# Start-up loads of the edge arrays (sources, targets, weights), the constant fills, and the semaphores that order them

A Trainium2 kernel in raw Bass, reviewed for correctness before it was run.

## The reference

~~~python
import numpy as np
import jax
import jax.numpy as jnp
def _softmax(x, axis=-1):
    return jax.nn.softmax(x, axis=axis)
def _gelu(x):
    return jax.nn.gelu(x, approximate=True)
def _silu(x):
    return jax.nn.silu(x)
def _sigmoid(x):
    return jax.nn.sigmoid(x)
def _layernorm(x, axis=-1, eps=1e-05):
    m = jnp.mean(x, axis=axis, keepdims=True)
    v = jnp.var(x, axis=axis, keepdims=True)
    return (x - m) / jnp.sqrt(v + eps)
def _scatter_add(tgt, idx, src, axis=0):
    return tgt.at[idx].add(src)
def _segment_sum(src, seg, n):
    return jax.ops.segment_sum(src, seg, n)
kernel_name = 'mk_gnn_ffn_d1_gnn_r32_29fac0'
def setup_inputs(seed: int=0):
    np.random.seed(seed)
    _w = jnp.asarray
    def _rec_inputs():
        import jax
        import jax.numpy as jnp
        _gk = jax.random.key(seed)
        x = -0.0002117 + 1 * jax.random.normal(jax.random.fold_in(_gk, 1), (3125, 256), jnp.float32)
        src = jax.random.randint(jax.random.fold_in(_gk, 2), (50000,), 0, 3125, jnp.int32)
        dst = jax.random.randint(jax.random.fold_in(_gk, 3), (50000,), 0, 3125, jnp.int32)
        _o = jnp.argsort(dst, stable=True)
        src = src[_o]
        dst = dst[_o]
        edge_weight = jax.random.uniform(jax.random.fold_in(_gk, 12), (50000,), jnp.float32, 0.0, 1)
        return (x, src, dst, edge_weight)
    x, src, dst, edge_weight = _rec_inputs()
    def _L0_gnn_setup():
        import jax, jax.numpy as jnp
        import numpy as np
        N_NODES = 3125
        N_EDGES = 100000
        IN_FEATS = 256
        OUT_FEATS = 256
        key = jax.random.key(seed)
        k1, k2, k3, k4, k5, k6 = jax.random.split(key, 6)
        features = jax.random.normal(k1, (N_NODES, IN_FEATS), dtype=jnp.float32)
        edge_src = jax.random.randint(k2, (N_EDGES,), 0, N_NODES, dtype=jnp.int64)
        edge_dst = jnp.sort(jax.random.randint(k3, (N_EDGES,), 0, N_NODES, dtype=jnp.int64))
        edge_weight = jax.random.uniform(k4, (N_EDGES,), dtype=jnp.float32)
        bound = 1.0 / np.sqrt(IN_FEATS)
        W = jax.random.uniform(k5, (OUT_FEATS, IN_FEATS), dtype=jnp.float32, minval=-bound, maxval=bound)
        b = jax.random.uniform(k6, (OUT_FEATS,), dtype=jnp.float32, minval=-bound, maxval=bound)
        return {'features': features, 'edge_src': edge_src, 'edge_dst': edge_dst, 'edge_weight': edge_weight, 'W': W, 'b': b}
    _L0_gnn_all = _L0_gnn_setup()
    _L0_gnn_in = {k: v for k, v in _L0_gnn_all.items() if k in ('W', 'b')}
    del _L0_gnn_all
    def _L0_ffn_setup():
        import jax, jax.numpy as jnp
        import numpy as np
        B, A = (128, 8)
        IN, OUT = (256, 256)
        SH1, SH2 = (256, 128)
        EH1, EH2 = (128, 64)
        E, TOPK = (4, 2)
        def _shared_mlp(x, W1, b1, W2, b2, W3, b3):
            h = jax.nn.relu(x @ W1 + b1)
            h = jax.nn.relu(h @ W2 + b2)
            return h @ W3 + b3
        def _experts_mlp(x, eW1, eb1, eW2, eb2, eW3, eb3):
            h = jax.nn.relu(jnp.einsum('baf,efh->ebah', x, eW1) + eb1[:, None, None, :])
            h = jax.nn.relu(jnp.einsum('ebah,ehg->ebag', h, eW2) + eb2[:, None, None, :])
            o = jnp.einsum('ebag,ego->ebao', h, eW3) + eb3[:, None, None, :]
            return jnp.moveaxis(o, 0, -1)
        key = jax.random.key(seed)
        ks = jax.random.split(key, 16)
        s = 0.05
        return {'x': jax.random.normal(ks[0], (B, A, IN), jnp.float32), 'sW1': jax.random.normal(ks[1], (IN, SH1), jnp.float32) * s, 'sb1': jnp.zeros((SH1,), jnp.float32), 'sW2': jax.random.normal(ks[2], (SH1, SH2), jnp.float32) * s, 'sb2': jnp.zeros((SH2,), jnp.float32), 'sW3': jax.random.normal(ks[3], (SH2, OUT), jnp.float32) * s, 'sb3': jnp.zeros((OUT,), jnp.float32), 'eW1': jax.random.normal(ks[4], (E, IN, EH1), jnp.float32) * s, 'eb1': jnp.zeros((E, EH1), jnp.float32), 'eW2': jax.random.normal(ks[5], (E, EH1, EH2), jnp.float32) * s, 'eb2': jnp.zeros((E, EH2), jnp.float32), 'eW3': jax.random.normal(ks[6], (E, EH2, OUT), jnp.float32) * s, 'eb3': jnp.zeros((E, OUT), jnp.float32), 'gW': jax.random.normal(ks[7], (IN, E), jnp.float32) * s, 'gb': jnp.zeros((E,), jnp.float32)}
    _L0_ffn_all = _L0_ffn_setup()
    _L0_ffn_in = {k: v for k, v in _L0_ffn_all.items() if k in ('sW1', 'sb1', 'sW2', 'sb2', 'sW3', 'sb3', 'eW1', 'eb1', 'eW2', 'eb2', 'eW3', 'eb3', 'gW', 'gb')}
    del _L0_ffn_all
    return {'x': x, 'src': src, 'dst': dst, 'edge_weight': edge_weight, 'L0_gnn_W': _L0_gnn_in['W'], 'L0_gnn_b': _L0_gnn_in['b'], 'L0_ffn_sW1': _L0_ffn_in['sW1'], 'L0_ffn_sb1': _L0_ffn_in['sb1'], 'L0_ffn_sW2': _L0_ffn_in['sW2'], 'L0_ffn_sb2': _L0_ffn_in['sb2'], 'L0_ffn_sW3': _L0_ffn_in['sW3'], 'L0_ffn_sb3': _L0_ffn_in['sb3'], 'L0_ffn_eW1': _L0_ffn_in['eW1'], 'L0_ffn_eb1': _L0_ffn_in['eb1'], 'L0_ffn_eW2': _L0_ffn_in['eW2'], 'L0_ffn_eb2': _L0_ffn_in['eb2'], 'L0_ffn_eW3': _L0_ffn_in['eW3'], 'L0_ffn_eb3': _L0_ffn_in['eb3'], 'L0_ffn_gW': _L0_ffn_in['gW'], 'L0_ffn_gb': _L0_ffn_in['gb']}
def reference(x, src, dst, edge_weight, L0_gnn_W, L0_gnn_b, L0_ffn_sW1, L0_ffn_sb1, L0_ffn_sW2, L0_ffn_sb2, L0_ffn_sW3, L0_ffn_sb3, L0_ffn_eW1, L0_ffn_eb1, L0_ffn_eW2, L0_ffn_eb2, L0_ffn_eW3, L0_ffn_eb3, L0_ffn_gW, L0_ffn_gb):
    import jax
    import jax.numpy as jnp
    def _L0_gnn_ref(features, edge_src, edge_dst, edge_weight, W, b):
        import jax, jax.numpy as jnp
        import numpy as np
        N_NODES = 3125
        N_EDGES = 100000
        IN_FEATS = 256
        OUT_FEATS = 256
        msgs = features[edge_src] * edge_weight[:, None]
        agg = jax.ops.segment_sum(msgs, edge_dst, num_segments=N_NODES, indices_are_sorted=True)
        return jnp.einsum('ni,oi->no', agg, W) + b
    def _L0_ffn_ref(x, sW1, sb1, sW2, sb2, sW3, sb3, eW1, eb1, eW2, eb2, eW3, eb3, gW, gb):
        import jax, jax.numpy as jnp
        import numpy as np
        B, A = (128, 8)
        IN, OUT = (256, 256)
        SH1, SH2 = (256, 128)
        EH1, EH2 = (128, 64)
        E, TOPK = (4, 2)
        def _shared_mlp(x, W1, b1, W2, b2, W3, b3):
            h = jax.nn.relu(x @ W1 + b1)
            h = jax.nn.relu(h @ W2 + b2)
            return h @ W3 + b3
        def _experts_mlp(x, eW1, eb1, eW2, eb2, eW3, eb3):
            h = jax.nn.relu(jnp.einsum('baf,efh->ebah', x, eW1) + eb1[:, None, None, :])
            h = jax.nn.relu(jnp.einsum('ebah,ehg->ebag', h, eW2) + eb2[:, None, None, :])
            o = jnp.einsum('ebag,ego->ebao', h, eW3) + eb3[:, None, None, :]
            return jnp.moveaxis(o, 0, -1)
        all_out = _experts_mlp(x, eW1, eb1, eW2, eb2, eW3, eb3)
        shared = _shared_mlp(x, sW1, sb1, sW2, sb2, sW3, sb3)
        gates = jax.nn.softmax(x @ gW + gb, axis=-1)
        topv, topi = jax.lax.top_k(gates, TOPK)
        topw = jax.nn.softmax(topv, axis=-1)
        sel = jnp.take_along_axis(all_out, topi[:, :, None, :], axis=-1)
        gated = jnp.sum(sel * topw[:, :, None, :], axis=-1)
        return shared + gated
    x = x + _L0_gnn_ref(_layernorm(x, axis=-1), src, dst, edge_weight, L0_gnn_W, L0_gnn_b)
    x = x + _L0_ffn_ref(_layernorm(x, axis=-1)[None], L0_ffn_sW1, L0_ffn_sb1, L0_ffn_sW2, L0_ffn_sb2, L0_ffn_sW3, L0_ffn_sb3, L0_ffn_eW1, L0_ffn_eb1, L0_ffn_eW2, L0_ffn_eb2, L0_ffn_eW3, L0_ffn_eb3, L0_ffn_gW, L0_ffn_gb)[0]
    return x
_drawn_inputs = setup_inputs
def setup_inputs(seed=0):
    import zlib
    import numpy as np
    out = dict(_drawn_inputs(seed))
    spreads = {'L0_ffn_sb1': (0.0, 0.671),
     'L0_ffn_sb2': (0.0, 0.318),
     'L0_ffn_sb3': (0.0, 0.1),
     'L0_ffn_eb1': (0.0, 0.8),
     'L0_ffn_eb2': (0.0, 0.794),
     'L0_ffn_eb3': (0.0, 0.1),
     'L0_ffn_gb': (0.0, 0.615)}
    factors = {}
    for name, (base, spread) in spreads.items():
        noise = np.random.default_rng([zlib.crc32(name.encode()), seed]).standard_normal(out[name].shape)
        drawn = base * np.exp(spread * noise) if base else spread * noise
        out[name] = jnp.asarray(drawn.astype(out[name].dtype))
    for name, factor in factors.items():
        out[name] = (out[name] * factor).astype(out[name].dtype)
    return out
~~~

## The kernel before

This version passed the check below.

Parts that the change does not touch are left out, as marked.

~~~python
from contextlib import ExitStack
import concourse.bass as bass
from concourse import mybir
P = 128
F32 = mybir.dt.float32
BF16 = mybir.dt.bfloat16
I32 = mybir.dt.int32
ALU = mybir.AluOpType
ACT = mybir.ActivationFunctionType
AX_X = mybir.AxisListType.X
LN_EPS = 1e-5
N_NODES, N_EDGES, D = 3125, 50000, 256
KD = D // P
N_TILES = -(-N_NODES // P)
TAIL = N_NODES - (N_TILES - 1) * P
PAIR = 2 * P
N_PAIRS = N_NODES // PAIR
N_CHUNKS = -(-N_EDGES // P)
TAIL_EDGES = N_EDGES - (N_CHUNKS - 1) * P
STEP = 8
BATCH = 8
PER_PAIR = PAIR // STEP
BATCHES = PER_PAIR // BATCH
COLS = -(-N_CHUNKS // BATCH) * BATCH
MARGIN = 44
WINDOW = STEP + 2 * MARGIN
LAST_CHUNKS = N_CHUNKS - N_PAIRS * PER_PAIR
LONE, END = N_PAIRS - 1, N_PAIRS
LOW = -(-MARGIN // STEP)
CARRY = STEP * LOW + MARGIN
SUMS = PAIR + CARRY
END_CHUNK = -(-(P + MARGIN) // STEP)
E = 4
H1 = 6
GEN = 4
assert N_EDGES == N_NODES * P // STEP and COLS % GEN == 0 and SUMS <= 512
assert LAST_CHUNKS <= BATCH and 2 * BATCH < END_CHUNK and N_TILES == 2 * N_PAIRS + 1
assert STEP * END_CHUNK + MARGIN - P <= CARRY
class WorkingSet:
    pass
def build(nc, x, ends, ends_tail, wgt, wgt_tail, gnn_wt, gnn_b, sw1, ew1, b1,
          sw2, ew2, b2, sw3, ew3, b3, gate_w, gate_b, out, force_general=False):
    table = nc.dram_tensor("normalised_rows", [N_NODES, D], F32)
    with ExitStack() as ctx:
        def sb(name, shape, dt=F32):
            return ctx.enter_context(nc.sbuf_tensor(name, shape, dt))
        def bank(name):
            return ctx.enter_context(nc.psum_tensor(name, [P, 512], F32))
        def sem(name):
            return ctx.enter_context(nc.semaphore(name))
        x_sb = sb("x_sb", [P, N_TILES, D])
        xn_all = sb("xn_all", [P, N_TILES, D])
        stats0 = sb("stats0", [P, N_TILES, 6])
        mv0 = sb("mv0", [P, N_TILES, 2])
        std0 = sb("std0", [P, N_TILES])
        rstd0 = sb("rstd0", [P, N_TILES])
        row_stats = sb("row_stats", [P, PER_PAIR, 6])
        row_mv = sb("row_mv", [P, PER_PAIR, 2])
        row_std = sb("row_std", [P, PER_PAIR])
        row_rstd = sb("row_rstd", [P, PER_PAIR])
        row_shift = sb("row_shift", [P, PER_PAIR])
        shift0 = sb("shift0", [P, N_TILES])
        eps = sb("eps", [P, 1])
        ends_all = sb("ends_all", [P, COLS, 2], I32)
        src_all, dst_i = ends_all[:, :, 0], ends_all[:, :, 1]
        dst_f = sb("dst_f", [P, COLS])
        rel_all = sb("rel_all", [P, COLS])
        w_all = sb("w_all", [P, COLS])
        starts = sb("starts", [P, COLS])
        away = sb("away", [P, COLS])
        away_max = sb("away_max", [P, 1])
        farthest = sb("farthest", [1, 1])
        flag = sb("flag", [1, 1], I32)
        src_now = sb("src_now", [P, 2, PER_PAIR], I32)
        rel_now = sb("rel_now", [P, 2, PER_PAIR])
        w_now = sb("w_now", [P, 2, PER_PAIR])
        rows = sb("rows", [P, PER_PAIR, D])
        select = sb("select", [P, PER_PAIR, WINDOW])
        ident = sb("ident", [P, P])
        iota = sb("iota", [P, P])
        before = sb("before", [P, E, E])
        owner = sb("owner", [E + 1, 2, P])
        zero_l = sb("zero_l", [1, P], BF16)
        zero_r = sb("zero_r", [1, 512], BF16)
        gnn_wt_sb = sb("gnn_wt_sb", [P, KD, D])
        gnn_b_sb = sb("gnn_b_sb", [P, D])
        sw1_sb = sb("sw1_sb", [P, KD, D])
        ew1_sb = sb("ew1_sb", [P, KD, E, P])
        b1_sb = sb("b1_sb", [P, H1])
# ... lines 90 to 120 left out
            u.rank = sb(f"rank_{k}", [P, 2, E])
            u.kept = sb(f"kept_{k}", [P, 2, E])
            u.ktotal = sb(f"ktotal_{k}", [P, 2])
            u.kinv = sb(f"kinv_{k}", [P, 2])
            u.mix = sb(f"mix_{k}", [P, 2, E + 1])
            u.mix_t = sb(f"mix_t_{k}", [E + 1, PAIR])
            u.h1 = sb(f"h1_{k}", [P, H1, PAIR])
            u.h2 = sb(f"h2_{k}", [P, 3, PAIR])
            u.y = sb(f"y_{k}", [P, 2, D])
            sets.append(u)
        agg_all = xn_all[:, :, :].rearrange("p t d -> p (t d)").rearrange("p (k n) -> p k n", k=KD)
        agg_ps = [ctx.enter_context(nc.psum_tensor(f"agg{k}_ps", [P, KD, 512], F32)) for k in range(2)]
        sets[0].tok_ps = bank("tok_ps")
        sets[0].mid_ps = bank("mid_ps")
        sets[0].hid_ps = [bank(f"hid{k}_ps") for k in range(2)]
        sets[1].tok_ps, sets[1].mid_ps = agg_ps[1][:, 0, :], agg_ps[1][:, 1, :]
        sets[1].hid_ps = [agg_ps[0][:, k, :] for k in range(2)]
        gen_select = select[:, :, :].rearrange("p j n -> p (j n)")[:, 0:GEN * P].rearrange(
            "p (j n) -> p j n", j=GEN)
        def by_half(t):
            return t[:, :].rearrange("p (k n) -> p k n", k=2)
        LG = 0
        MT = P
        s_x = [sem(f"s_x{g}") for g in range(7)]
        s_ends = sem("s_ends")
        s_edges = sem("s_edges")
        s_w = sem("s_w")
        s_pad = sem("s_pad")
        s_x_pad = sem("s_x_pad")
        s_const = sem("s_const")
        s_stats0 = sem("s_stats0")
        s_var0 = sem("s_var0")
        s_std0 = sem("s_std0")
        s_rstd0 = sem("s_rstd0")
        s_shift0 = sem("s_shift0")
        s_normed = sem("s_normed")
        s_normed_v = sem("s_normed_v")
        s_row_stats = sem("s_row_stats")
        s_row_var = sem("s_row_var")
        s_row_std = sem("s_row_std")
        s_row_rstd = sem("s_row_rstd")
        s_row_shift = sem("s_row_shift")
        s_row_normed = sem("s_row_normed")
        s_edge = sem("s_edge")
        s_resid = sem("s_resid")
        s_table = sem("s_table")
        s_away = sem("s_away")
        s_away_t = sem("s_away_t")
        s_flag = sem("s_flag")
        s_src = sem("s_src")
        s_staged = sem("s_staged")
        s_rows = [sem(f"s_rows{j}") for j in range(PER_PAIR)]
        s_select = [sem(f"s_select{b}") for b in range(BATCHES)]
        s_used = [sem(f"s_used{b}") for b in range(BATCHES)]
        s_summed = sem("s_summed")
        s_copied = sem("s_copied")
        s_combined = sem("s_combined")
        steps_of_pair = (
            "lin x1 stats var std rstd xn turned xt logits h1a h1b h1 l2 h2 mix mix_turned spread mixt mixed end y "
            "logit top low ex total inv gate gtop ahead tied tied_before glow gex order rank kept "
            "ktotal kinv").split()
        s = {n: sem("ffn_" + n) for n in steps_of_pair}
        s_l1 = [sem(f"s_l1_{k}") for k in range(3)]
        s_held = {n: sem(f"s_held_{n}") for n in ("pool", "pe", "dve")}
        s_out = sem("s_out")
        s_gen_rows = [sem(f"s_gen_rows{j}") for j in range(GEN)]
        s_gen_idx = sem("s_gen_idx")
        s_gen_rel = sem("s_gen_rel")
        s_gen_sel = sem("s_gen_sel")
        s_gen_sum = sem("s_gen_sum")
        s_gen_add = sem("s_gen_add")
        groups = [(4 * g, 4) for g in range(6)] + [(N_TILES - 1, 1)]
        ROWS_AFTER = 3
        N_LOADS = 16
        block = ctx.enter_context(nc.Block())
        def unit(q):
            if isinstance(q, int) and q == LONE:
                return 2 * q, 1, P, sets[0]
            if isinstance(q, int) and q == END:
                return 2 * q - 1, 2, P + TAIL, sets[1]
            return q * 2, 2, PAIR, sets[0]
        def set_is_used(q):
            return not (isinstance(q, int) and q in (0, END))
        @block.sync
        def _(sp):
            sp.dma_start(ends_all[:, 0:N_CHUNKS - 1, :], ends).then_inc(s_ends, 16)
            sp.dma_start(w_all[:, 0:N_CHUNKS - 1], wgt).then_inc(s_edges, 16)
            for g, (t0, n) in enumerate(groups):
                if n == 4:
                    sp.dma_start(x_sb[:, t0:t0 + n, :],
                                 x[t0 * P:(t0 + n) * P, :].rearrange("(t p) d -> p t d", p=P)
                                 ).then_inc(s_x[g], 16)
                else:
                    sp.wait_ge(s_x_pad, 1)
                    sp.dma_start(x_sb[0:TAIL, t0, :], x[t0 * P:N_NODES, :]).then_inc(s_x[g], 16)
            for g, (t0, n) in enumerate(groups):
                sp.wait_ge(s_normed, g + 1)
                sp.wait_ge(s_normed_v, min(g + 1, 6))
                if n == 4:
                    sp.dma_start(table[t0 * P:(t0 + n) * P, :].rearrange("(t p) d -> p t d", p=P),
                                 xn_all[:, t0:t0 + n, :]).then_inc(s_table, 16)
                else:
                    sp.dma_start(table[t0 * P:N_NODES, :], xn_all[0:TAIL, t0, :]).then_inc(s_table, 16)
            def load(dst_ap, src_ap):
                sp.dma_start(dst_ap, src_ap).then_inc(s_w, 16)
            sp.wait_ge(s_pad, 6)
            load(gnn_b_sb[:, :], gnn_b.to_broadcast([P, D]))
            load(gnn_wt_sb[:, :, :], gnn_wt.rearrange("(k p) n -> p k n", p=P))
            load(gate_w_sb[:, :, :], gate_w.rearrange("(k p) n -> p k n", p=P))
            load(gate_b_sb[:, :], gate_b.to_broadcast([P, E]))
            load(sw1_sb[:, :, :], sw1.rearrange("(k p) n -> p k n", p=P))
            load(ew1_sb[:, :, :, :], ew1)
            for e in range(E):
                half = 64 * (e % 2)
                load(ew2_sb[:, e, half:half + 64], ew2[e])
            load(b1_sb[:, :], b1)
            load(sw2_sb[:, :, :], sw2.rearrange("(k p) n -> p k n", p=P))
            load(b2_sb[:, :], b2)
            load(sw3_sb[:, :], sw3)
            load(ew3_sb[:, :, :], ew3)
            load(b3_sb[:, :], b3)
            def store(q):
                tile, T, tok, u = unit(q)
                sp.wait_ge(s["y"], q + 1)
                whole = tok // P
                sp.dma_start(out[bass.ds(tile * P, whole * P), :].rearrange("(t p) d -> p t d", p=P),
                             u.y[:, 0:whole, :]).then_inc(s_out, 16)
                if whole < T:
                    sp.dma_start(out[N_NODES - TAIL:N_NODES, :], u.y[0:TAIL, whole, :]).then_inc(s_out, 16)
            with sp.Fori(0, LONE) as q:
                store(q)
            store(LONE)
            store(END)
            sp.wait_ge(s_out, 16 * (END + 2))
        @block.gpsimd
        def _(pool):
            pool.iota(starts[:, :], pattern=[[STEP, COLS]], base=-MARGIN, channel_multiplier=0,
                      allow_small_or_imprecise_dtypes=True).then_inc(s_const, 1)
            pool.iota(iota[:, :], pattern=[[1, P]], base=0, channel_multiplier=0,
                      allow_small_or_imprecise_dtypes=True).then_inc(s_const, 1)
            pool.memset(ident[:, :], 0.0).then_inc(s_const, 1)
            pool.memset(before[:, :, :], 1.0).then_inc(s_const, 1)
            pool.memset(owner[:, :, :], 1.0).then_inc(s_const, 1)
            pool.wait_ge(s_const, 5)
            pool.affine_select(out=ident[:, :], in_=ident[:, :], compare_op=ALU.not_equal, fill=1.0,
                               base=0, pattern=[[-1, P]], channel_multiplier=1).then_inc(s_const, 1)
            pool.affine_select(out=before[:, :, :], in_=before[:, :, :], compare_op=ALU.is_gt,
                               fill=0.0, base=0, pattern=[[1, E], [-1, E]],
                               channel_multiplier=0).then_inc(s_const, 1)
            pool.affine_select(out=owner[:, :, :], in_=owner[:, :, :], compare_op=ALU.is_ge,
                               fill=0.0, base=0, pattern=[[P, 2], [1, P]],
                               channel_multiplier=-64).then_inc(s_const, 1)
            pool.wait_ge(s_const, 8)
            pool.affine_select(out=owner[:, :, :], in_=owner[:, :, :], compare_op=ALU.is_ge,
                               fill=0.0, base=63, pattern=[[-P, 2], [-1, P]],
                               channel_multiplier=64).then_inc(s_const, 1)
            pool.wait_ge(s_src, 1)
            for j in range(PER_PAIR):
                pool.indirect_dma_start(
                    rows[:, j, :], None, x[:, :],
                    bass.IndirectOffsetOnAxis(ap=src_now[:, 0, j:j + 1], axis=0)
                ).then_inc(s_rows[j], 16)
            pool.wait_ge(s_table, 16 * len(groups))
            pool.wait_ge(s_flag, 1)
            def gather_pair(i, parity, chunks=PER_PAIR):
                pool.wait_ge(s_staged, i + 1)
                pool.sem_inc(s_held["pool"], 1)
                for j in range(chunks):
                    if j % BATCH == 0:
                        pool.wait_ge(s_used[j // BATCH], i)
                        pool.sem_inc(s_held["pool"], 1)
                    pool.indirect_dma_start(
                        rows[:, j, :], None, table[:, :],
                        bass.IndirectOffsetOnAxis(ap=src_now[:, parity, j:j + 1], axis=0)
                    ).then_inc(s_rows[j], 16)
            with pool.If(pool.value_load(flag[0:1, 0:1], min_val=0, max_val=1)):
                pool.wait_ge(s_row_normed, 1)
                with pool.Fori(0, COLS // GEN) as g:
                    pool.wait_ge(s_gen_idx, g + 1)
                    pool.sem_inc(s_held["pool"], 1)
                    for j in range(GEN):
                        pool.indirect_dma_start(
                            rows[:, j, :], None, table[:, :],
                            bass.IndirectOffsetOnAxis(ap=src_now[:, 1, j:j + 1], axis=0)
                        ).then_inc(s_gen_rows[j], 16)
            with pool.Else():
                gather_pair(1, 1)
                with pool.Fori(2, N_PAIRS, 2) as i:
                    gather_pair(i, 0)
                    gather_pair(i + 1, 1)
                gather_pair(N_PAIRS, 0, LAST_CHUNKS)
        @block.scalar
        def _(act):
            act.wait_ge(s_pad, 2)
            act.dma_start(ends_all[0:TAIL_EDGES, N_CHUNKS - 1:N_CHUNKS, :],
                          ends_tail).then_inc(s_edges, 16)
            act.dma_start(w_all[0:TAIL_EDGES, N_CHUNKS - 1:N_CHUNKS], wgt_tail).then_inc(s_edges, 16)
            act.wait_ge(s_pad, 7)
            def normalise_rows(b):
                c = slice(b * BATCH, (b + 1) * BATCH)
                act.wait_ge(s_row_var, b + 1)
                act.activation(row_std[:, c], row_mv[:, c, 1], ACT.Sqrt,
                               bias=eps[:, :]).then_inc(s_row_std, 1)
                act.wait_ge(s_row_shift, b + 1)
                for j in range(b * BATCH, (b + 1) * BATCH):
                    last = act.activation(rows[:, j, :], rows[:, j, :], ACT.Identity,
                                          bias=row_shift[:, j:j + 1], scale=row_rstd[:, j:j + 1])
                last.then_inc(s_row_normed, 1)
            for g, (t0, n) in enumerate(groups):
                r = P if n == 4 else TAIL
                act.wait_ge(s_var0, g + 1)
                act.activation(std0[0:r, t0:t0 + n], mv0[0:r, t0:t0 + n, 1], ACT.Sqrt,
                               bias=eps[0:r, :]).then_inc(s_std0, 1)
                act.wait_ge(s_shift0, g + 1)
                for t in range(t0, t0 + min(n, 3)):
                    last = act.activation(xn_all[0:r, t, :], x_sb[0:r, t, :], ACT.Identity,
                                          bias=shift0[0:r, t:t + 1], scale=rstd0[0:r, t:t + 1])
                last.then_inc(s_normed, 1)
                if g == ROWS_AFTER - 1:
                    normalise_rows(0)
            def copy_sums(q, parity):
                act.wait_ge(s_summed, q + 1)
# ... lines 343 to 408 left out
                    ffn(q + 1)
                copy_sums(LONE, 1)
                std_a, xt_a, ex_a, h1a_a, gex_a, h1b_a, h1_a, h2_a = ffn_steps(LONE)
                std_b, xt_b, ex_b, h1a_b, gex_b, h1b_b, h1_b, h2_b = ffn_steps(END)
                for step in (std_a,
                             lambda: copy_sums(END, 0),
                             xt_a,
                             std_b,
                             h1a_a,
                             ex_a,
                             h1b_a,
                             h1_a,
                             xt_b,
                             gex_a,
                             h2_a,
                             ex_b,
                             h1a_b,
                             gex_b,
                             h1b_b,
                             h1_b,
                             h2_b):
                    step()
        @block.tensor
        def _(pe):
            pe.wait_ge(s_const, 9)
            pe.wait_ge(s_away, 1)
            pe.transpose(sets[0].mid_ps[0:1, 0:P], away_max[:, :], ident[:, :]).then_inc(s_away_t, 1)
            pe.wait_ge(s_flag, 1)
            pe.wait_ge(s_pad, 7)
            def clear(parity):
                for k in range(KD):
                    pe.matmul(agg_ps[parity][:, k, 0:SUMS], zero_l[:, :], zero_r[:, 0:SUMS],
                              start=True, stop=False, skip_group_check=True)
            def add_chunk(j, parity, first_node):
                skip = max(-first_node, 0)
                for k in range(KD):
                    last = pe.matmul(agg_ps[parity][:, k, first_node + skip:first_node + WINDOW],
                                     rows[:, j, k * P:(k + 1) * P], select[:, j, skip:],
                                     start=False, stop=False, skip_group_check=True)
                return last
            def ffn(q, ready, sums_q):
                tile, T, tok, u = unit(q)
                used = set_is_used(q)
                n = q + 1
                rows_of = [min(tok - t * P, P) for t in range(T)]
                def linear():
                    if isinstance(q, int) and q == 0:
                        pe.wait_ge(s_w, 16 * N_LOADS)
                    pe.wait_ge(ready[0], ready[1])
                    if used:
                        pe.wait_ge(s["y"], q)
                    for t in range(T):
                        for k in range(KD):
# ... lines 462 to 465 left out
                def turn():
# ... lines 467 to 469 left out
                    for t in range(T):
                        for k in range(KD):
                            last = pe.transpose(u.mid_ps[:, k * PAIR + t * P:k * PAIR + (t + 1) * P],
                                                u.xn[:, t, k * P:(k + 1) * P], ident[:, :])
                    last.then_inc(s["turned"], 1)
                def logits():
# ... lines 476 to 502 left out
                def turn_gates():
                    pe.wait_ge(s["mix"], n)
                    for t in range(T):
                        last = pe.transpose(u.mid_ps[0:E + 1, MT + t * P:MT + (t + 1) * P],
                                            u.mix[:, t, :], ident[:, :])
                    last.then_inc(s["mix_turned"], 1)
                def spread():
                    pe.wait_ge(s["mixt"], n)
                    pe.wait_ge(s["x1"], n)
                    for k in range(2):
                        last = pe.matmul(by_half(u.tok_ps)[:, k, 0:tok], owner[:, k, :],
                                         u.mix_t[:, 0:tok], start=True, stop=True)
                    last.then_inc(s["spread"], 1)
                def layer3():
                    pe.wait_ge(s["mixed"], n)
                    for t in range(T):
                        o = u.tok_ps[0:rows_of[t], t * D:(t + 1) * D]
                        c = slice(t * P, t * P + rows_of[t])
                        pe.matmul(o, u.h2[:, 0, c], sw3_sb[:, :], start=True, stop=False)
                        for k in range(2):
# ... lines 523 to 527 left out
            def pair(i, parity):
# ... lines 529 to 531 left out
                if not first:
# ... lines 533 to 537 left out
                    if last_pair:
                        steps = {8: [lin], 12: [trn], 15: [lgt, l1a], 16: [l1b], 17: [l1c], 21: [tgt, l2], 23: [spr], 27: [l3]}
                for j in range(PER_PAIR):
                    if j % BATCH == 0:
                        pe.wait_ge(s_select[j // BATCH], i + 1)
# ... lines 543 to 571 left out
            with pe.If(pe.value_load(flag[0:1, 0:1], min_val=0, max_val=1)):
                with pe.Fori(0, COLS // GEN) as g:
                    for j in range(GEN):
                        pe.wait_ge(s_gen_rows[j], 16 * (g + 1))
# ... lines 576 to 605 left out
                lin_b, trn_b, lgt_b, l1a_b, l1b_b, l1c_b, tgt_b, l2_b, spr_b, l3_b = ffn(
                    END, (s_combined, END), sums[0])
                last_chunks({0: [lin_a], 6: [trn_a]})
                for step in (lin_b,
                             lgt_a,
                             l1a_a,
                             l1b_a,
                             l1c_a,
                             trn_b,
                             l2_a,
                             lgt_b,
                             l1a_b,
                             tgt_a,
                             l1b_b,
                             spr_a,
                             l1c_b,
                             tgt_b,
                             l2_b,
                             spr_b,
                             l3_a,
                             l3_b):
                    step()
        @block.vector
        def _(dve):
            dve.memset(x_sb[:, N_TILES - 1, :], 0.0).then_inc(s_x_pad, 1)
            dve.memset(ends_all[:, N_CHUNKS - 1:COLS, :], N_NODES - 1).then_inc(s_pad, 1)
            dve.memset(w_all[:, N_CHUNKS - 1:COLS], 0.0).then_inc(s_pad, 1)
            dve.memset(ew2_sb[:, :, :], 0.0).then_inc(s_pad, 1)
            dve.memset(zero_l[:, :], 0.0).then_inc(s_pad, 1)
            dve.memset(zero_r[:, :], 0.0).then_inc(s_pad, 1)
            for u in sets:
                last = dve.memset(u.mix[:, :, :], 1.0)
            last.then_inc(s_pad, 1)
            dve.memset(eps[:, :], LN_EPS).then_inc(s_pad, 1)
            def stage(i, parity, n=PER_PAIR):
                if not (isinstance(i, int) and i < 2):
                    dve.wait_ge(s_used[BATCHES - 1], i - 1)
                c = bass.ds(i * PER_PAIR, n)
                if not (isinstance(i, int) and i == 0):
                    dve.tensor_copy(src_now[:, parity, 0:n], src_all[:, c])
                dve.tensor_copy(rel_now[:, parity, 0:n], rel_all[:, c])
                dve.tensor_copy(w_now[:, parity, 0:n], w_all[:, c]).then_inc(s_staged, 1)
            def selectors(i, b, parity):
                if b == 0:
                    dve.wait_ge(s_staged, i + 1)
                if not (isinstance(i, int) and i == 0):
                    dve.wait_ge(s_used[b], i)
                for j in range(b * BATCH, (b + 1) * BATCH):
                    last = dve.tensor_scalar(select[:, j, :], iota[:, 0:WINDOW],
                                             rel_now[:, parity, j:j + 1], w_now[:, parity, j:j + 1],
                                             ALU.is_equal, ALU.mult)
                last.then_inc(s_select[b], 1)
            dve.wait_ge(s_ends, 16)
            dve.tensor_copy(src_now[:, 0, :], src_all[:, 0:PER_PAIR]).then_inc(s_src, 1)
            def statistics(g):
                t0, n = groups[g]
                r = P if n == 4 else TAIL
                dve.wait_ge(s_x[g], 16)
                for t in range(t0, t0 + n):
                    last = dve.bn_stats(stats0[0:r, t, :], x_sb[0:r, t, :])
                last.then_inc(s_stats0, 1)
                dve.wait_ge(s_stats0, g + 1)
                for t in range(t0, t0 + n):
                    last = dve.bn_aggr(mv0[0:r, t, :], stats0[0:r, t, :])
                last.then_inc(s_var0, 1)
            def reciprocals(g):
                t0, n = groups[g]
                r = P if n == 4 else TAIL
                dve.wait_ge(s_std0, g + 1)
                dve.reciprocal(rstd0[0:r, t0:t0 + n], std0[0:r, t0:t0 + n]).then_inc(s_rstd0, 1)
                dve.wait_ge(s_rstd0, g + 1)
                dve.scalar_tensor_tensor(out=shift0[0:r, t0:t0 + n], in0=mv0[0:r, t0:t0 + n, 0],
                                         scalar=-1.0, in1=rstd0[0:r, t0:t0 + n],
                                         op0=ALU.mult, op1=ALU.mult).then_inc(s_shift0, 1)
                if n == 4:
                    t = t0 + 3
                    dve.tensor_scalar(xn_all[:, t, :], x_sb[:, t, :], mv0[:, t, 0:1],
                                      rstd0[:, t:t + 1], ALU.subtract,
                                      ALU.mult).then_inc(s_normed_v, 1)
            def edge_tables():
                dve.wait_ge(s_edges, 16 * 3)
                dve.wait_ge(s_const, 9)
                dve.tensor_copy(dst_f[:, :], dst_i).then_inc(s_edge, 1)
                dve.wait_ge(s_edge, 1)
                dve.tensor_tensor(rel_all[:, :], dst_f[:, :], starts[:, :], ALU.subtract).then_inc(s_edge, 1)
                dve.wait_ge(s_edge, 2)
                dve.tensor_scalar(away[:, :], rel_all[:, :], (WINDOW - 1) / 2, None,
                                  ALU.subtract).then_inc(s_edge, 1)
                dve.wait_ge(s_edge, 3)
                dve.tensor_reduce(away_max[:, :], away[:, :], AX_X, ALU.max,
                                  apply_absolute_value=True).then_inc(s_away, 1)
            def choose_path():
                dve.wait_ge(s_away_t, 1)
                dve.tensor_reduce(farthest[:, :], sets[0].mid_ps[0:1, 0:P], AX_X, ALU.max).then_inc(s_away, 1)
                dve.wait_ge(s_away, 2)
                dve.tensor_scalar(flag[:, :], farthest[:, :], -1.0 if force_general else WINDOW / 2, None,
                                  ALU.is_gt).then_inc(s_flag, 1)
            def row_statistics(b):
                c = slice(b * BATCH, (b + 1) * BATCH)
                for j in range(b * BATCH, (b + 1) * BATCH):
                    dve.wait_ge(s_rows[j], 16)
                    last = dve.bn_stats(row_stats[:, j, :], rows[:, j, :])
                last.then_inc(s_row_stats, 1)
                dve.wait_ge(s_row_stats, b + 1)
                for j in range(b * BATCH, (b + 1) * BATCH):
                    last = dve.bn_aggr(row_mv[:, j, :], row_stats[:, j, :])
                last.then_inc(s_row_var, 1)
                dve.wait_ge(s_row_std, b + 1)
                dve.reciprocal(row_rstd[:, c], row_std[:, c]).then_inc(s_row_rstd, 1)
                dve.wait_ge(s_row_rstd, b + 1)
                dve.scalar_tensor_tensor(out=row_shift[:, c], in0=row_mv[:, c, 0], scalar=-1.0,
                                         in1=row_rstd[:, c], op0=ALU.mult,
                                         op1=ALU.mult).then_inc(s_row_shift, 1)
            edge_tables()
            statistics(0)
            for g in range(1, len(groups)):
                statistics(g)
                reciprocals(g - 1)
                if g == ROWS_AFTER:
                    row_statistics(0)
                    choose_path()
                    stage(0, 0)
                    selectors(0, 0, 0)
            reciprocals(len(groups) - 1)
            dve.wait_ge(s_flag, 1)
            def add_bias(q):
                if isinstance(q, int) and q == 0:
                    dve.wait_ge(s_w, 16 * N_LOADS)
                    dve.wait_ge(s_normed, len(groups))
                tile, T, _, _ = unit(q)
                xq = x_sb[:, bass.ds(tile, T), :]
                dve.tensor_tensor(xq, xq, gnn_b_sb[:, :].unsqueeze(1).to_broadcast([P, T, D]),
                                  ALU.add).then_inc(s_resid, 1)
            def ffn(q):
                tile, T, tok, u = unit(q)
                used = set_is_used(q)
                n = q + 1
                def residual():
                    dve.wait_ge(s_resid, n)
                    dve.wait_ge(s["lin"], n)
                    if used:
                        dve.wait_ge(s["y"], q)
                    dve.tensor_tensor(u.x1[:, 0:T, :], by_half(u.tok_ps)[:, 0:T, :],
                                      x_sb[:, bass.ds(tile, T), :], ALU.add).then_inc(s["x1"], 1)
                    dve.wait_ge(s["x1"], n)
                    for t in range(T):
                        last = dve.bn_stats(u.stats[:, t, :], u.x1[:, t, :])
                    last.then_inc(s["stats"], 1)
                    dve.wait_ge(s["stats"], n)
# ... lines 755 to 767 left out
                def route():
                    R = slice(0, P), slice(0, T)
# ... lines 770 to 795 left out
                    dve.tensor_tensor(u.tied[R], u.tied[R],
                                      before[:, :, :].unsqueeze(1).to_broadcast(two),
                                      ALU.mult).then_inc(s["tied_before"], 1)
                    dve.wait_ge(s["tied_before"], n)
# ... lines 800 to 831 left out
                return residual, route, keep_turned, weigh, finish
            def pair(i, parity, next_n=PER_PAIR):
                first = isinstance(i, int) and i == 0
                if first:
# ... lines 836 to 852 left out
                keep_turned()
                if next_n == PER_PAIR:
                    selectors(i + 1, 1, 1 - parity)
                weigh()
# ... lines 857 to 875 left out
            with dve.If(dve.value_load(flag[0:1, 0:1], min_val=0, max_val=1)):
                dve.wait_ge(s_table, 16 * len(groups))
                dve.memset(agg_all[:, :, :], 0.0).then_inc(s_gen_add, 1)
                dve.wait_ge(s_select[0], 1)
                with dve.Fori(0, COLS // GEN) as g:
                    dve.wait_ge(s_gen_add, g * N_TILES + 1)
                    c = bass.ds(g * GEN, GEN)
                    dve.tensor_copy(w_now[:, 0, 0:GEN], w_all[:, c])
                    dve.tensor_copy(rel_now[:, 0, 0:GEN], dst_f[:, c]).then_inc(s_gen_rel, 1)
                    dve.tensor_copy(src_now[:, 1, 0:GEN], src_all[:, c]).then_inc(s_gen_idx, 1)
                    with dve.Fori(0, N_TILES) as t:
                        step = g * N_TILES + t + 1
# ... lines 888 to 899 left out
                        dve.tensor_tensor(so_far, so_far,
                                          agg_ps[0][:, :, 0:P],
                                          ALU.add).then_inc(s_gen_add, 1)
                dve.wait_ge(s_gen_add, (COLS // GEN) * N_TILES + 1)
                run(0)
                with dve.Fori(1, LONE) as q:
# ... lines 906 to 925 left out
                             route_b,
                             weigh_a,
                             turned_b,
                             weigh_b,
                             finish_a,
                             finish_b):
                    step()
def kernel(x, src, dst, edge_weight, L0_gnn_W, L0_gnn_b, L0_ffn_sW1, L0_ffn_sb1, L0_ffn_sW2,
           L0_ffn_sb2, L0_ffn_sW3, L0_ffn_sb3, L0_ffn_eW1, L0_ffn_eb1, L0_ffn_eW2, L0_ffn_eb2,
           L0_ffn_eW3, L0_ffn_eb3, L0_ffn_gW, L0_ffn_gb):
    import numpy as np
    import concourse.bacc as bacc
    from concourse.bass_utils import run_bass_kernel_spmd
    def chunks(a):
        a = np.asarray(a)
        whole = (N_CHUNKS - 1) * P
        return a[:whole].reshape(N_CHUNKS - 1, P).T, a[whole:].reshape(TAIL_EDGES, 1)
    def row(a):
        return np.asarray(a).reshape(1, -1)
    ew1 = np.asarray(L0_ffn_eW1).reshape(E, KD, P, P).transpose(2, 1, 0, 3)
    ew3 = np.asarray(L0_ffn_eW3).reshape(2, P, D).transpose(1, 0, 2)
    b1 = np.concatenate([np.asarray(L0_ffn_sb1).reshape(2, P), np.asarray(L0_ffn_eb1)]).T
    b2 = np.concatenate([row(L0_ffn_sb2), np.asarray(L0_ffn_eb2).reshape(2, P)]).T
    b3 = np.concatenate([np.asarray(L0_ffn_eb3), row(L0_ffn_sb3)])
    ends = [np.stack(a, axis=2) for a in zip(chunks(src), chunks(dst))]
    laid = [x, *ends, *chunks(edge_weight), np.asarray(L0_gnn_W).T, row(L0_gnn_b),
            L0_ffn_sW1, ew1, b1, L0_ffn_sW2, L0_ffn_eW2, b2, L0_ffn_sW3, ew3, b3, L0_ffn_gW,
            row(L0_ffn_gb)]
    names = ["x", "ends", "ends_tail", "wgt", "wgt_tail", "gnn_wt", "gnn_b", "sw1",
             "ew1", "b1", "sw2", "ew2", "b2", "sw3", "ew3", "b3", "gate_w", "gate_b"]
    nc = bacc.Bacc("TRN2", target_bir_lowering=False, num_devices=1)
    arrays, args = {}, []
    for name, a in zip(names, laid):
        a = np.ascontiguousarray(a)
        arrays[f"in_{name}"] = a
        args.append(nc.dram_tensor(f"in_{name}", a.shape, mybir.dt.from_np(a.dtype),
                                   kind="ExternalInput").ap())
    out = nc.dram_tensor("out", (N_NODES, D), F32, kind="ExternalOutput").ap()
    build(nc, *args, out)
    return run_bass_kernel_spmd(nc, [arrays], core_ids=[0]).results[0]["out"]
~~~

## The change

The change shortens the start of the kernel. The first pair's source indices go by DMA straight into `src_now[:, 0, :]`, so the Pool engine can begin gathering without waiting for the whole edge table and a Vector copy. Sources and targets become separate tensors whose bulk loads are placed between and after the loads of `x`, and the edge tables are computed after the first group's statistics. The constant fills move from Pool to Vector, leaving Pool free to reach its gathers sooner.

~~~diff
--- before.py
+++ after.py
@@ -37,9 +37,9 @@
 assert LAST_CHUNKS <= BATCH and 2 * BATCH < END_CHUNK and N_TILES == 2 * N_PAIRS + 1
 assert STEP * END_CHUNK + MARGIN - P <= CARRY
 class WorkingSet:
     pass
-def build(nc, x, ends, ends_tail, wgt, wgt_tail, gnn_wt, gnn_b, sw1, ew1, b1,
+def build(nc, x, src, src_tail, dst, dst_tail, wgt, wgt_tail, gnn_wt, gnn_b, sw1, ew1, b1,
           sw2, ew2, b2, sw3, ew3, b3, gate_w, gate_b, out, force_general=False):
     table = nc.dram_tensor("normalised_rows", [N_NODES, D], F32)
     with ExitStack() as ctx:
         def sb(name, shape, dt=F32):
@@ -60,10 +60,10 @@
         row_rstd = sb("row_rstd", [P, PER_PAIR])
         row_shift = sb("row_shift", [P, PER_PAIR])
         shift0 = sb("shift0", [P, N_TILES])
         eps = sb("eps", [P, 1])
-        ends_all = sb("ends_all", [P, COLS, 2], I32)
-        src_all, dst_i = ends_all[:, :, 0], ends_all[:, :, 1]
+        src_all = sb("src_all", [P, COLS], I32)
+        dst_i = sb("dst_i", [P, COLS], I32)
         dst_f = sb("dst_f", [P, COLS])
         rel_all = sb("rel_all", [P, COLS])
         w_all = sb("w_all", [P, COLS])
         starts = sb("starts", [P, COLS])
@@ -141,13 +141,15 @@
             return t[:, :].rearrange("p (k n) -> p k n", k=2)
         LG = 0
         MT = P
         s_x = [sem(f"s_x{g}") for g in range(7)]
-        s_ends = sem("s_ends")
+        s_first_src = sem("s_first_src")
         s_edges = sem("s_edges")
+        s_src = sem("s_src")
         s_w = sem("s_w")
         s_pad = sem("s_pad")
         s_x_pad = sem("s_x_pad")
+        s_filled = sem("s_filled")
         s_const = sem("s_const")
         s_stats0 = sem("s_stats0")
         s_var0 = sem("s_var0")
         s_std0 = sem("s_std0")
@@ -166,9 +168,8 @@
         s_table = sem("s_table")
         s_away = sem("s_away")
         s_away_t = sem("s_away_t")
         s_flag = sem("s_flag")
-        s_src = sem("s_src")
         s_staged = sem("s_staged")
         s_rows = [sem(f"s_rows{j}") for j in range(PER_PAIR)]
         s_select = [sem(f"s_select{b}") for b in range(BATCHES)]
         s_used = [sem(f"s_used{b}") for b in range(BATCHES)]
@@ -202,18 +203,22 @@
         def set_is_used(q):
             return not (isinstance(q, int) and q in (0, END))
         @block.sync
         def _(sp):
-            sp.dma_start(ends_all[:, 0:N_CHUNKS - 1, :], ends).then_inc(s_ends, 16)
-            sp.dma_start(w_all[:, 0:N_CHUNKS - 1], wgt).then_inc(s_edges, 16)
+            sp.dma_start(src_now[:, 0, :], src[:, 0:PER_PAIR]).then_inc(s_first_src, 16)
             for g, (t0, n) in enumerate(groups):
                 if n == 4:
                     sp.dma_start(x_sb[:, t0:t0 + n, :],
                                  x[t0 * P:(t0 + n) * P, :].rearrange("(t p) d -> p t d", p=P)
                                  ).then_inc(s_x[g], 16)
+                    if g == 0:
+                        sp.dma_start(dst_i[:, 0:N_CHUNKS - 1], dst).then_inc(s_edges, 16)
+                    if g == 1:
+                        sp.dma_start(w_all[:, 0:N_CHUNKS - 1], wgt).then_inc(s_edges, 16)
                 else:
                     sp.wait_ge(s_x_pad, 1)
                     sp.dma_start(x_sb[0:TAIL, t0, :], x[t0 * P:N_NODES, :]).then_inc(s_x[g], 16)
+            sp.dma_start(src_all[:, 0:N_CHUNKS - 1], src).then_inc(s_src, 16)
             for g, (t0, n) in enumerate(groups):
                 sp.wait_ge(s_normed, g + 1)
                 sp.wait_ge(s_normed_v, min(g + 1, 6))
                 if n == 4:
@@ -222,9 +227,9 @@
                 else:
                     sp.dma_start(table[t0 * P:N_NODES, :], xn_all[0:TAIL, t0, :]).then_inc(s_table, 16)
             def load(dst_ap, src_ap):
                 sp.dma_start(dst_ap, src_ap).then_inc(s_w, 16)
-            sp.wait_ge(s_pad, 6)
+            sp.wait_ge(s_pad, 4)
             load(gnn_b_sb[:, :], gnn_b.to_broadcast([P, D]))
             load(gnn_wt_sb[:, :, :], gnn_wt.rearrange("(k p) n -> p k n", p=P))
             load(gate_w_sb[:, :, :], gate_w.rearrange("(k p) n -> p k n", p=P))
             load(gate_b_sb[:, :], gate_b.to_broadcast([P, E]))
@@ -257,25 +262,22 @@
             pool.iota(starts[:, :], pattern=[[STEP, COLS]], base=-MARGIN, channel_multiplier=0,
                       allow_small_or_imprecise_dtypes=True).then_inc(s_const, 1)
             pool.iota(iota[:, :], pattern=[[1, P]], base=0, channel_multiplier=0,
                       allow_small_or_imprecise_dtypes=True).then_inc(s_const, 1)
-            pool.memset(ident[:, :], 0.0).then_inc(s_const, 1)
-            pool.memset(before[:, :, :], 1.0).then_inc(s_const, 1)
-            pool.memset(owner[:, :, :], 1.0).then_inc(s_const, 1)
-            pool.wait_ge(s_const, 5)
+            pool.wait_ge(s_filled, 3)
             pool.affine_select(out=ident[:, :], in_=ident[:, :], compare_op=ALU.not_equal, fill=1.0,
                                base=0, pattern=[[-1, P]], channel_multiplier=1).then_inc(s_const, 1)
             pool.affine_select(out=before[:, :, :], in_=before[:, :, :], compare_op=ALU.is_gt,
                                fill=0.0, base=0, pattern=[[1, E], [-1, E]],
                                channel_multiplier=0).then_inc(s_const, 1)
             pool.affine_select(out=owner[:, :, :], in_=owner[:, :, :], compare_op=ALU.is_ge,
                                fill=0.0, base=0, pattern=[[P, 2], [1, P]],
                                channel_multiplier=-64).then_inc(s_const, 1)
-            pool.wait_ge(s_const, 8)
+            pool.wait_ge(s_const, 5)
             pool.affine_select(out=owner[:, :, :], in_=owner[:, :, :], compare_op=ALU.is_ge,
                                fill=0.0, base=63, pattern=[[-P, 2], [-1, P]],
                                channel_multiplier=64).then_inc(s_const, 1)
-            pool.wait_ge(s_src, 1)
+            pool.wait_ge(s_first_src, 16)
             for j in range(PER_PAIR):
                 pool.indirect_dma_start(
                     rows[:, j, :], None, x[:, :],
                     bass.IndirectOffsetOnAxis(ap=src_now[:, 0, j:j + 1], axis=0)
@@ -310,13 +312,14 @@
                     gather_pair(i + 1, 1)
                 gather_pair(N_PAIRS, 0, LAST_CHUNKS)
         @block.scalar
         def _(act):
-            act.wait_ge(s_pad, 2)
-            act.dma_start(ends_all[0:TAIL_EDGES, N_CHUNKS - 1:N_CHUNKS, :],
-                          ends_tail).then_inc(s_edges, 16)
-            act.dma_start(w_all[0:TAIL_EDGES, N_CHUNKS - 1:N_CHUNKS], wgt_tail).then_inc(s_edges, 16)
-            act.wait_ge(s_pad, 7)
+            last_chunk = slice(N_CHUNKS - 1, N_CHUNKS)
+            act.wait_ge(s_pad, 3)
+            act.dma_start(dst_i[0:TAIL_EDGES, last_chunk], dst_tail).then_inc(s_edges, 16)
+            act.dma_start(w_all[0:TAIL_EDGES, last_chunk], wgt_tail).then_inc(s_edges, 16)
+            act.dma_start(src_all[0:TAIL_EDGES, last_chunk], src_tail).then_inc(s_src, 16)
+            act.wait_ge(s_pad, 8)
             def normalise_rows(b):
                 c = slice(b * BATCH, (b + 1) * BATCH)
                 act.wait_ge(s_row_var, b + 1)
                 act.activation(row_std[:, c], row_mv[:, c, 1], ACT.Sqrt,
@@ -429,13 +432,13 @@
                              h2_b):
                     step()
         @block.tensor
         def _(pe):
-            pe.wait_ge(s_const, 9)
+            pe.wait_ge(s_const, 6)
             pe.wait_ge(s_away, 1)
             pe.transpose(sets[0].mid_ps[0:1, 0:P], away_max[:, :], ident[:, :]).then_inc(s_away_t, 1)
             pe.wait_ge(s_flag, 1)
-            pe.wait_ge(s_pad, 7)
+            pe.wait_ge(s_pad, 8)
             def clear(parity):
                 for k in range(KD):
                     pe.matmul(agg_ps[parity][:, k, 0:SUMS], zero_l[:, :], zero_r[:, 0:SUMS],
                               start=True, stop=False, skip_group_check=True)
@@ -626,11 +629,15 @@
                              l3_b):
                     step()
         @block.vector
         def _(dve):
+            dve.memset(ident[:, :], 0.0).then_inc(s_filled, 1)
+            dve.memset(before[:, :, :], 1.0).then_inc(s_filled, 1)
+            dve.memset(owner[:, :, :], 1.0).then_inc(s_filled, 1)
+            dve.memset(dst_i[:, N_CHUNKS - 1:COLS], N_NODES - 1).then_inc(s_pad, 1)
+            dve.memset(src_all[:, N_CHUNKS - 1:COLS], N_NODES - 1).then_inc(s_pad, 1)
+            dve.memset(w_all[:, N_CHUNKS - 1:COLS], 0.0).then_inc(s_pad, 1)
             dve.memset(x_sb[:, N_TILES - 1, :], 0.0).then_inc(s_x_pad, 1)
-            dve.memset(ends_all[:, N_CHUNKS - 1:COLS, :], N_NODES - 1).then_inc(s_pad, 1)
-            dve.memset(w_all[:, N_CHUNKS - 1:COLS], 0.0).then_inc(s_pad, 1)
             dve.memset(ew2_sb[:, :, :], 0.0).then_inc(s_pad, 1)
             dve.memset(zero_l[:, :], 0.0).then_inc(s_pad, 1)
             dve.memset(zero_r[:, :], 0.0).then_inc(s_pad, 1)
             for u in sets:
@@ -654,10 +661,8 @@
                     last = dve.tensor_scalar(select[:, j, :], iota[:, 0:WINDOW],
                                              rel_now[:, parity, j:j + 1], w_now[:, parity, j:j + 1],
                                              ALU.is_equal, ALU.mult)
                 last.then_inc(s_select[b], 1)
-            dve.wait_ge(s_ends, 16)
-            dve.tensor_copy(src_now[:, 0, :], src_all[:, 0:PER_PAIR]).then_inc(s_src, 1)
             def statistics(g):
                 t0, n = groups[g]
                 r = P if n == 4 else TAIL
                 dve.wait_ge(s_x[g], 16)
@@ -683,10 +688,10 @@
                                       rstd0[:, t:t + 1], ALU.subtract,
                                       ALU.mult).then_inc(s_normed_v, 1)
             def edge_tables():
                 dve.wait_ge(s_edges, 16 * 3)
-                dve.wait_ge(s_const, 9)
-                dve.tensor_copy(dst_f[:, :], dst_i).then_inc(s_edge, 1)
+                dve.wait_ge(s_const, 6)
+                dve.tensor_copy(dst_f[:, :], dst_i[:, :]).then_inc(s_edge, 1)
                 dve.wait_ge(s_edge, 1)
                 dve.tensor_tensor(rel_all[:, :], dst_f[:, :], starts[:, :], ALU.subtract).then_inc(s_edge, 1)
                 dve.wait_ge(s_edge, 2)
                 dve.tensor_scalar(away[:, :], rel_all[:, :], (WINDOW - 1) / 2, None,
@@ -715,19 +720,21 @@
                 dve.wait_ge(s_row_rstd, b + 1)
                 dve.scalar_tensor_tensor(out=row_shift[:, c], in0=row_mv[:, c, 0], scalar=-1.0,
                                          in1=row_rstd[:, c], op0=ALU.mult,
                                          op1=ALU.mult).then_inc(s_row_shift, 1)
-            edge_tables()
             statistics(0)
             for g in range(1, len(groups)):
+                if g == 1:
+                    edge_tables()
                 statistics(g)
                 reciprocals(g - 1)
                 if g == ROWS_AFTER:
                     row_statistics(0)
                     choose_path()
                     stage(0, 0)
                     selectors(0, 0, 0)
             reciprocals(len(groups) - 1)
+            dve.wait_ge(s_src, 16 * 2)
             dve.wait_ge(s_flag, 1)
             def add_bias(q):
                 if isinstance(q, int) and q == 0:
                     dve.wait_ge(s_w, 16 * N_LOADS)
@@ -946,13 +953,12 @@
     ew3 = np.asarray(L0_ffn_eW3).reshape(2, P, D).transpose(1, 0, 2)
     b1 = np.concatenate([np.asarray(L0_ffn_sb1).reshape(2, P), np.asarray(L0_ffn_eb1)]).T
     b2 = np.concatenate([row(L0_ffn_sb2), np.asarray(L0_ffn_eb2).reshape(2, P)]).T
     b3 = np.concatenate([np.asarray(L0_ffn_eb3), row(L0_ffn_sb3)])
-    ends = [np.stack(a, axis=2) for a in zip(chunks(src), chunks(dst))]
-    laid = [x, *ends, *chunks(edge_weight), np.asarray(L0_gnn_W).T, row(L0_gnn_b),
+    laid = [x, *chunks(src), *chunks(dst), *chunks(edge_weight), np.asarray(L0_gnn_W).T, row(L0_gnn_b),
             L0_ffn_sW1, ew1, b1, L0_ffn_sW2, L0_ffn_eW2, b2, L0_ffn_sW3, ew3, b3, L0_ffn_gW,
             row(L0_ffn_gb)]
-    names = ["x", "ends", "ends_tail", "wgt", "wgt_tail", "gnn_wt", "gnn_b", "sw1",
+    names = ["x", "src", "src_tail", "dst", "dst_tail", "wgt", "wgt_tail", "gnn_wt", "gnn_b", "sw1",
              "ew1", "b1", "sw2", "ew2", "b2", "sw3", "ew3", "b3", "gate_w", "gate_b"]
     nc = bacc.Bacc("TRN2", target_bir_lowering=False, num_devices=1)
     arrays, args = {}, []
     for name, a in zip(names, laid):
~~~

## The check

The check is the build for the chip, then a run in the instruction-level simulator with its race detector on. The run must end, and the outputs must be finite and agree with the reference within bounds. The ways it can end:

A. it passes
B. a data race: two accesses to the same memory (SBUF, PSUM or DRAM) that nothing orders, a PSUM bank conflict among them
C. a semaphore race: a wait that different increments can meet, or an increment or clear that is not ordered with a wait and can change what the wait sees
D. deadlock or hang: instructions wait on each other for ever, whether the build finds the cycle, the simulator stops, or the run times out
E. NaN or inf turns up in an output or on the way
F. wrong values: finite, but they differ from the reference by more than the check allows
G. a read of memory that was never written or still holds another tile's data, or an access out of bounds
H. the build refuses the kernel: no space, an operand or instruction that the hardware rules do not allow, or a check of the builder such as low-precision accumulation
I. the chip stops the program with an error

## The review, before the run

**Edge loads and `s_edges` (highest risk).** The old code put three DMAs on `s_edges`: `wgt`, `ends_tail` and `wgt_tail`. `dve.wait_ge(s_edges, 16 * 3)` was then the full count, and the bulk `ends` load had its own `s_ends`.

The new code puts four DMAs on it.
- SP issues `dma_start(dst_i[:, 0:N_CHUNKS - 1], dst)` after x group 0.
- SP issues `dma_start(w_all[:, 0:N_CHUNKS - 1], wgt)` after x group 1.
- ACT issues `dst_tail` and `wgt_tail` after `s_pad` reaches 3.

The total is 64, but `edge_tables` still waits for 48. No other visible wait on `s_edges` exists.

Any three of the four loads can meet that wait, and nothing orders the fourth increment with it. The Trainium skill (DMA: Bandwidth & Descriptors) says DMA completion is not FIFO per issuing engine. It also says that DMAs in flight on one semaphore can fill each other's count. SP program order therefore does not help.

There are two consequences.
- If `dst` is the late load, `dve.tensor_copy(dst_f[:, :], dst_i[:, :])` reads bytes still being written.
- If `wgt` is late, which is likely because it queues behind two x groups, this wait does not order `stage(0, 0)`, which copies `w_all[:, 0:32]` into `w_now`, against that load.

The wait itself is ambiguous before either read happens. Elsewhere the file gives a DMA its own semaphore (`s_x[g]`, `s_rows[j]`) or waits for the full count (`s_table`, `s_w`).

**`s_src`.** The bulk `src` load and `src_tail` add up to 32, and `dve.wait_ge(s_src, 16 * 2)` is the full count. It precedes every visible read of `src_all`, because `stage(0, 0)` skips the source copy. Safe.

**`src_now[:, 0, :]`.** One DMA on `s_first_src` writes it, and Pool waits for 16 before the 32 gathers. The next writer is `stage(2, 0)`, which waits on `s_used`. That chain passes through `s_rows`, the gathers and `s_first_src`. The general path writes only parity 1. Safe.

**`s_pad`.** Vector increments in order: `dst_i` 1, `src_all` 2, `w_all` 3, `ew2` 4, `zero_l` 5, `zero_r` 6, `mix` 7, `eps` 8. ACT's wait for 3 covers the tail columns. SP's wait for 4 covers `ew2_sb`. The waits for 8 in ACT and PE cover `eps` and the zero operands. Safe.

**`s_filled` and `s_const`.** Three Vector fills meet `pool.wait_ge(s_filled, 3)`. Two iotas and three selects give 5, which is the wait before the second `owner` select. That select makes 6, which PE and Vector wait for. Safe.

**Column ranges.** `N_CHUNKS` is 391 and `COLS` is 392. Bulk loads write columns 0 to 389, the memsets write 390 and 391, and the tails write partitions 0 to 79 of column 390. The bulk loads and memsets are disjoint, and the tails follow the memsets. Nothing is left unwritten.

**Layouts and arguments.** `names`, `laid` and the parameters of `build` agree in order. `src[:, 0:PER_PAIR]` is [128, 32] int32 and matches its target. The two new tensors take the space of `ends_all`.

**Deadlock.** Moving `edge_tables` behind `statistics(0)` adds only a wait on x group 0. The ACT and SP loads it needs depend on early memsets or on nothing. `x_sb`'s last tile is still cleared before SP waits on `s_x_pad`. No cycle was found, and a threshold that is too low cannot block.

**Numerics.** Arithmetic and PSUM use are unchanged.

The place that deserves the least trust is `dve.wait_ge(s_edges, 16 * 3)` against four loads. The ambiguous wait should be reported as a semaphore race. The unordered read of `dst_i` is the same fault seen as a data race.

Chances: A 5%, B 16%, C 73%, D 1%, E 1%, F 1%, G 2%, H 1%, I 0%.

Forecast: C

## The result

The version failed with a semaphore race.

~~~text
SemaphoreRace: DVE (I-2264) waits for semaphore $108 s_edges >= 48, which can be met by Activation (I-632) (incremented it to 16), SP (I-54) (incremented it to 32), Activation (I-633) (incremented it to 48) and also by SP (I-54) (incremented it to 32), Activation (I-633) (incremented it to 48), SP (I-56) (incremented it to 64): on hardware the wait may pass after either.
~~~

## The repair

A later version passed the same check. Against the failing version:

~~~diff
--- before.py
+++ after.py
@@ -682,19 +682,19 @@
                 dve.scalar_tensor_tensor(out=shift0[0:r, t0:t0 + n], in0=mv0[0:r, t0:t0 + n, 0],
                                          scalar=-1.0, in1=rstd0[0:r, t0:t0 + n],
                                          op0=ALU.mult, op1=ALU.mult).then_inc(s_shift0, 1)
                 if n == 4:
                     t = t0 + 3
                     dve.tensor_scalar(xn_all[:, t, :], x_sb[:, t, :], mv0[:, t, 0:1],
                                       rstd0[:, t:t + 1], ALU.subtract,
                                       ALU.mult).then_inc(s_normed_v, 1)
             def edge_tables():
-                dve.wait_ge(s_edges, 16 * 3)
+                dve.wait_ge(s_edges, 16 * 4)
                 dve.wait_ge(s_const, 6)
                 dve.tensor_copy(dst_f[:, :], dst_i[:, :]).then_inc(s_edge, 1)
                 dve.wait_ge(s_edge, 1)
                 dve.tensor_tensor(rel_all[:, :], dst_f[:, :], starts[:, :], ALU.subtract).then_inc(s_edge, 1)
                 dve.wait_ge(s_edge, 2)
                 dve.tensor_scalar(away[:, :], rel_all[:, :], (WINDOW - 1) / 2, None,
                                   ALU.subtract).then_inc(s_edge, 1)
                 dve.wait_ge(s_edge, 3)
                 dve.tensor_reduce(away_max[:, :], away[:, :], AX_X, ALU.max,
~~~

## Why

**The fault.** One semaphore received a fourth producer while its wait kept the old count.

Before the change, three loads raised `s_edges`: `wgt` from SP, and `ends_tail` and `wgt_tail` from the Scalar engine's queue. `dve.wait_ge(s_edges, 16 * 3)` was therefore the full total. The bulk load of `ends` had `s_ends` to itself.

The change splits sources from targets and drops `s_ends`. The bulk target load joins `s_edges` with `sp.dma_start(dst_i[:, 0:N_CHUNKS - 1], dst).then_inc(s_edges, 16)`. The producers are now `dst`, `wgt`, `dst_tail` and `wgt_tail`, which give 4 × 16 = 64. `edge_tables` still waits for 48.

**How the message comes about.** Only two SP instructions raise `s_edges`, so I-54 and I-56 are `dst` and `wgt`. `dst` stands first in code, and one load, that of x group 1, stands between them. The two Activation instructions, I-632 and I-633, are the tails in code order, `dst_tail` and then `wgt_tail`.

The counts in the message give the order seen by the simulator: I-632 to 16, I-54 to 32, I-633 to 48, I-56 to 64. In that order the wait is met before `wgt` has counted. The tool's second set, I-54, I-633 and I-56, leaves out `dst_tail` instead. Two different sets of increments satisfy the same wait, so passing it proves neither `dst_tail` nor the bulk `wgt` complete. Both of the tool's sets contain `dst` and `wgt_tail`, but nothing orders the four loads among themselves, so either of those could be the late one as well.

**What lies behind the wait.** `dve.tensor_copy(dst_f[:, :], dst_i[:, :])` follows after one further wait, on `s_const`, and needs both `dst` and `dst_tail`. Later, `stage(0, 0)` copies `w_all[:, 0:32]` into `w_now`, which needs the bulk `wgt`. No line shown orders the read of `dst_i` against its loads except this wait.

**The repair.** One line changes: `dve.wait_ge(s_edges, 16 * 4)`. The value 64 is all that the four loads can add, so no smaller set of increments meets it. Once it passes, all four have finished. The readers shown of `dst_i` and `w_all` come after it in the same engine's stream. This cures the ordering and does not merely silence the check, and the later version passed.

The wait cannot block for ever. SP issues `dst` and `wgt` before its first wait, `sp.wait_ge(s_x_pad, 1)`. The Scalar engine's loads need only `act.wait_ge(s_pad, 3)`, which the opening Vector memsets meet.

The moved fills, `s_first_src`, the new `s_src` count, the renumbered `s_pad` and `s_const` waits and the later place of `edge_tables()` all stay as they were. They have nothing to do with the failure.

**What the evidence does not settle.** The message reports the ambiguous wait alone, so it does not show whether a data race on `dst_i` or `w_all` would also have been reported, or whether any output would have been wrong. A separate semaphore for both weight loads, awaited in full before `stage(0, 0)`, with `s_edges` then awaited at 32, would let `edge_tables` start before the weights arrive (not run).

## On a chip

Yes, it could do harm: the Vector engine could pass the wait and read target indices that a load has not yet written, giving wrong sums with no error. The Trainium skill (DMA: Bandwidth & Descriptors) says a DMA raises its semaphore piecemeal as its engines finish and that loads sharing a semaphore fill each other's count, so 48 out of 64 might be reached with several of the four loads unfinished. How often this would happen here is not shown.

## The review in hindsight

The review named the right line and the right letter. The deciding step was to recount producers against the threshold: "The total is 64, but `edge_tables` still waits for 48." It also refused to treat SP program order as completion order, and it separated the ambiguous wait from the unordered read behind it, which settled C over B.

It singled out a late `wgt` as the likely case, and the simulator's first sequence is that case: I-56 arrives last, after 48 has been reached.

One point is left implicit. "Any three of the four loads can meet that wait" speaks of whole loads. By the skill page it cites, on a chip the 48 can also be made of parts of all four. This does not change the forecast.

## What to carry to other kernels

When a change splits a load or moves a DMA onto an existing semaphore, list every `then_inc` on that semaphore again and compare the sum with each wait. A wait below the full sum of independent DMAs names no particular one of them, whatever order they were issued in. Either wait for the total, after checking that every one of those loads can finish without the waiter, or give each load that must be awaited alone its own semaphore and recount what is left on the old one.
